# A change to a kernel

A Trainium2 kernel in raw Bass. Each change is traced through the code before it is run; then its result is given, and at the end why.

## The inputs

From the reference program:

~~~python
kernel_name = 'mk_conv_preact_d2_conv_nchw256_140a3e'
~~~

The reference program's inputs, by name, type and shape:

~~~text
x: float32 [1, 256, 96, 96]
L0_conv_Wq: float32 [256, 256]
L0_conv_bq: float32 [256]
L0_conv_Wk: float32 [256, 256]
L0_conv_bk: float32 [256]
L0_conv_Wv: float32 [256, 256]
L0_conv_bv: float32 [256]
L1_conv_weight_matrix: float32 [2304, 256]
~~~

## The kernel

This version passes the check below. Parts that the changes do not touch are left out, as marked.

~~~python
from contextlib import ExitStack
import numpy as np
import concourse.bass as bass
from concourse import mybir
ALU = mybir.AluOpType
ACT = mybir.ActivationFunctionType
AX = mybir.AxisListType
F32 = mybir.dt.float32
F32R = mybir.dt.float32r
BF16 = mybir.dt.bfloat16
U16 = mybir.dt.uint16
P = 128
C, H, W = 256, 96, 96
HALVES = C // P
PIX = H * W
TILES = PIX // P
CHUNK = 512
CHUNKS = PIX // CHUNK
CT = CHUNK // P
PAIRS = CHUNKS // 2
GROUPS = 32
GC = C // GROUPS
MODS = 8
NB = 25
QCOLS = C * W // P
ROUND = 2.0 ** 23
LOADS = 6
LOADW = PIX // LOADS
# ... lines 29 to 38 stand in the diff
        b = (b + 0x7FF + ((b >> 12) & 1)) & 0xFFFFF000
        return b.astype(np.uint32).view(np.float32)
    def bf16_bits(a):
        b = a.astype(np.float32).view(np.uint32).astype(np.uint64)
        return ((b + 0x7FFF + ((b >> 16) & 1)) >> 16).astype(np.uint16)
# ... lines 44 to 51 left out
    rest = fwd
    for part in range(3):
        bits = bf16_bits(rest)
        table[:, part, :NB] = bits
        rest = rest - bf16_value(bits)
# ... lines 57 to 65 left out
    for part, g in enumerate((prod(eh, ew) - prod(oh, ow), prod(eh, ow) + prod(oh, ew))):
        hi = f32r(g)
        lo = f32r(g - hi)
# ... lines 69 to 80 left out
def peeled(eng, count, body):
    body(0, True)
    with eng.Fori(1, count) as i:
        body(i, False)
def build(nc, x, wqT, bq, wvT, bv, wconv, forward, inverse, consts, out):
    ctx = ExitStack()
    with ctx:
        def sb(name, shape, dt=F32):
# ... lines 89 to 150 stand in the diff
        s_prep = sem("prep_done")
        s_ident = sem("bf16_identities")
        s_gps = sem("group_psum")
        s_gin = sem("group_in")
        s_var = sem("variance_ready")
        s_std = sem("std_ready")
        s_norm = sem("norm_ready")
        s_xn = sem("xn_ready")
        s_ext = sem("extrema_ready")
        s_qz = sem("level_scale_ready")
        s_abs, s_level, s_near, s_quant = (sem(n) for n in (
            "abs_ready", "level_ready", "nearest_ready", "quantised"))
        s_T, s_qT, s_dft = sem("transposed"), sem("qT_ready"), sem("sums_added")
        s_v, s_vout = sem("v_product"), sem("v_ready")
        s_ssb, s_stack_ps, s_stack = (sem(n) for n in ("sums_copied", "sums_stacked_psum", "sums_stacked"))
        s_field, s_sq, s_pow, s_fq = (sem(n) for n in (
            "field_ready", "squares_ready", "power_ready", "fq_ready"))
# ... lines 168 to 178 stand in the diff
                for i in range(LOADS):
                    sp.dma_start(xn[:, a, i * LOADW:(i + 1) * LOADW],
                                 x[a * P:(a + 1) * P, i * LOADW:(i + 1) * LOADW]).then_inc(s_x[a][i], 16)
                if a == 0:
                    sp.dma_start(cst[:, :], consts).then_inc(s_cst, 16)
            sp.dma_start(fwd_u16, forward.rearrange("p t k -> p (t k)")).then_inc(s_fwd, 16)
            sp.dma_start(wv_sb, wvT.rearrange("(a p) o -> p a o", p=P)).then_inc(s_wv, 16)
            sp.dma_start(wq_sb[:, :, :], wqT.rearrange("(a p) o -> p a o", p=P)).then_inc(s_wq, 16)
            sp.dma_start(bv_sb[:, :], bv).then_inc(s_bias, 16)
            sp.wait_ge(s_prep, 3)
# ... lines 189 to 207 stand in the diff
        @block.gpsimd
        def _(pool):
# ... lines 210 to 219 stand in the diff
            with pool.Fori(0, PAIRS) as i:
                for u in range(2):
                    pool.wait_ge(s_xr[u], 16 * (i + 1))
                    for a in range(HALVES):
# ... lines 224 to 233 stand in the diff
                act.wait_ge(s_var, n)
                act.activation(gn_t[:, 4, lo:hi], gn_t[:, 3, lo:hi], ACT.Sqrt).then_inc(s_std, 1)
            def normalise(a):
                act.wait_ge(s_norm, a + 1)
                with act.Fori(0, LOADS) as c:
                    v = xn[:, a, bass.ds(c * LOADW, LOADW)]
# ... lines 240 to 311 stand in the diff
                        act.wait_ge(s_mT, 2 * i + u - 1)
                    src = mask_px[:, bass.ds((2 * i + u) * CT * MODS, CT * MODS)].rearrange(
                        "p (t g k) -> p t g k", t=CT, g=1).broadcast_to([P, CT, P // MODS, MODS])
                    act.activation(mask_rep[:, u], src, ACT.Copy).then_inc(s_rep, 1)
            act.wait_ge(s_mask, 1)
# ... lines 317 to 329 stand in the diff
                pe.wait_ge(s_gin, 2 * n + 1)
                pe.matmul(small_ps[:, 8 * n:8 * n + hi - lo], group_mean, mv[:, lo:hi, 0],
                          start=True, stop=True).then_inc(s_gps, 1)
                pe.wait_ge(s_gin, 2 * n + 2)
# ... lines 334 to 405 stand in the diff
                    o = query_ps[:, 2 * u + t // 2, (t % 2) * C:(t % 2 + 1) * C]
                    for a in range(HALVES):
                        pe.matmul(o, fq[:, u, a, t * P:(t + 1) * P], wq_sb[:, a, :], start=a == 0, stop=False)
                    last = pe.matmul(o, ones_b[:, :], bq_parts[:, :], start=False, stop=True)
                last.then_inc(s_query, 1)
            pe.wait_ge(s_stack, 1)
            pe.wait_ge(s_wq, 16)
            pe.wait_ge(s_vout, 2 * CHUNKS)
# ... lines 414 to 426 left out
            def mask_transposes(i, first):
                for u in range(2):
                    pe.wait_ge(s_rep, 2 * i + u + 1)
                    if not first:
                        pe.wait_ge(s_gain, 4 * i + 2 * u - 2)
                    for t in range(CT):
                        last = pe.transpose(mask_ps[u][:, t * P:(t + 1) * P],
                                            mask_rep[:, u, t].rearrange("p g k -> p (g k)"), ident)
# ... lines 435 to 461 stand in the diff
            def step(ins):
                steps[0] += 1
                ins.then_inc(dve_step, 1)
                dve.wait_ge(dve_step, steps[0])
            def group_norm(layer, n, lo, hi):
                w = hi - lo
                row = [gn_t[:, j, lo:hi] for j in range(8)]
                for a in range(lo, hi):
                    ins = dve.bn_aggr(mv[:, a, :], stats[:, a].rearrange("p c s -> p (c s)"))
                ins.then_inc(s_gin, 1)
# ... lines 472 to 477 left out
                dve.tensor_tensor(row[2], row[2], mv[:, lo:hi, 1], ALU.add).then_inc(s_gin, 1)
# ... lines 479 to 488 left out
                dve.scalar_tensor_tensor(nbias[:, layer, lo:hi], row[1], -1.0, rstd[:, layer, lo:hi],
                                         ALU.mult, ALU.mult).then_inc(s_norm, 1)
            def half_stats(a):
                for i in range(LOADS):
                    dve.wait_ge(s_x[a][i], 16)
                    for j in range(LOADW // CHUNK):
                        ins = dve.bn_stats(stats[:, a, i * (LOADW // CHUNK) + j],
                                           xn[:, a, i * LOADW + j * CHUNK:i * LOADW + (j + 1) * CHUNK])
                step(ins)
            def extrema(a):
                with dve.Fori(0, LOADS) as c:
                    dve.wait_ge(s_xn, c + (1 + a * LOADS))
# ... lines 501 to 503 left out
                dve.wait_ge(s_ext, 2 * LOADS * (a + 1))
                z = [qz[:, j, a:a + 1] for j in range(6)]
                step(dve.tensor_reduce(z[0], ext[:, 0, 0:LOADS], AX.X, ALU.max))
                step(dve.tensor_reduce(z[1], ext[:, 1, 0:LOADS], AX.X, ALU.min))
                step(dve.tensor_tensor(z[2], z[0], z[1], ALU.subtract))
                step(dve.reciprocal(z[5], z[2]))
# ... lines 510 to 524 stand in the diff
            group_norm(0, 1, 1, 2)
            for j, sign in enumerate((1.0, -1.0)):
                ins = dve.tensor_scalar(ident_b[:, j], ident, sign, None, ALU.mult)
            ins.then_inc(s_ident, 1)
# ... lines 529 to 533 left out
            dve.wait_ge(s_bias, 16 * 4)
            for part in range(3):
                rows = slice(part * SBLK, part * SBLK + 1)
                src = bq_rows if part == 0 else bq_rest
                step(dve.tensor_copy(bq_cast[:, :], src[0:SK, :]))
# ... lines 539 to 568 stand in the diff
            for r in range(1, MODS * TILES // QCOLS):
                step(dve.tensor_tensor(qmax[:, 0:QCOLS], qmax[:, 0:QCOLS], qmax[:, r * QCOLS:(r + 1) * QCOLS],
                                       ALU.max))
            by_tile = mask_px.rearrange("p (t k) -> p k t", k=MODS)
            for k in range(MODS):
                t = 0
                while t < TILES:
                    col = (TILES * k + t) % QCOLS
                    n = min(TILES - t, QCOLS - col)
                    ins = dve.tensor_copy(by_tile[:, k, t:t + n], qmax[:, col:col + n])
                    t += n
            ins.then_inc(s_mask, 1)
            def gain(i, u, a):
                v = value[:, a, chunk(i, u)]
                dve.scalar_tensor_tensor(v, mask_ps[u][:, :], 1.0, v, ALU.add, ALU.mult).then_inc(s_gain, 1)
            def x1_stats(i, u):
                for a in range(HALVES):
                    dve.wait_ge(s_x1, 4 * i + 2 * u + a + 1)
                    dve.bn_stats(stats[:, a, bass.ds(2 * i + u, 1)].rearrange("p o s -> p (o s)"),
                                 value[:, a, chunk(i, u)]).then_inc(s_stat2, 1)
# ... lines 589 to 598 left out
            gains(PAIRS - 1, 1)
            x1_stats(PAIRS - 1, 0)
# ... lines 601 to 612 stand in the diff
    forward, inverse = frequency_tables()
    arrays = {
        "x": np.ascontiguousarray(np.asarray(x).reshape(C, PIX)),
        "wqT": np.ascontiguousarray(np.asarray(L0_conv_Wq).T),
# ... lines 617 to 623 stand in the diff
    }
    nc = bacc.Bacc("TRN2", target_bir_lowering=False, num_devices=1)
    aps = {n: nc.dram_tensor(n, a.shape, mybir.dt.from_np(a.dtype), kind="ExternalInput").ap()
           for n, a in arrays.items()}
    out = nc.dram_tensor("out", (C, PIX), F32, kind="ExternalOutput").ap()
# ... lines 629 to 631 left out
~~~

## The check

Each version is built for the chip and then run in the instruction-level simulator with its race detector on. The run must end, and the outputs must be finite and agree with the reference within bounds. A version can fail by a data race, a semaphore race, a deadlock, NaN or inf, wrong values, a read of memory that it has not written, or a refusal by the build. The simulator fills memory that was never written with NaN and refuses most reads of bytes that still belong to an earlier tile.

## Change 1, to the kernel above

~~~diff
--- before.py
+++ after.py
@@ -29,10 +29,16 @@
 EPS = 1e-5
 SBLK = 32
 SK = 3 * SBLK
-HP, WP = H + 2, W + 2
-CR = 4
+NK = 3 * HALVES
+POS = 6
+WT = 4
+CR = 16
+TR = CR // WT
 CCH = H // CR
 CW = CR * W
+XR = CR + 2
+VS = 3
+YS = 20
 def frequency_tables():
     def f32r(a):
         b = a.astype(np.float32).view(np.uint32).astype(np.uint64)
@@ -89,62 +95,72 @@
             return ctx.enter_context(nc.sbuf_tensor(name, shape, dt))
         def sem(name):
             return ctx.enter_context(nc.semaphore(name))
-        region_a = sb("region_a", [P, HALVES * HP * WP])
-        xn = region_a[:, 0:HALVES * PIX].rearrange("p (a n) -> p a n", a=HALVES)
-        padded = region_a[:, :].rearrange("p (a h w) -> p a h w", a=HALVES, h=HP)
         value = sb("value", [P, HALVES, PIX])
-        region_w = sb("region_w", [P, HALVES * 9 * C])
-        wc = region_w[:, :].rearrange("p (a t o) -> p a t o", a=HALVES, t=9)
+        rstd = sb("rstd", [P, 2, HALVES])
+        nbias = sb("nbias", [P, 2, HALVES])
+        zeros = sb("zeros", [P, HALVES, W])
+        front = ExitStack()
+        def fb(name, shape, dt=F32):
+            return front.enter_context(nc.sbuf_tensor(name, shape, dt))
+        with nc.sbuf_tensor("xn", [P, HALVES, PIX], F32) as xn:
+            pass
+        u_w = sb("u_w", [P, NK, POS, 2, C], F32R)
+        region_w = fb("region_w", [P, NK * 3 * C + 2 * MODS * TILES])
         fwd_words = TILES * SK // 2
         fwd_u16 = region_w[:, 0:fwd_words].bitcast(U16)
         fwd_sb = region_w[:, 0:fwd_words].bitcast(BF16)
-        qmax = region_w[:, fwd_words:fwd_words + MODS * TILES]
-        mask_px = region_w[:, fwd_words + MODS * TILES:fwd_words + 2 * MODS * TILES]
-        scratch = sb("scratch", [P, 6144])
-        absx = scratch[:, 0:1024].rearrange("p (u n) -> p u n", u=2)
-        level = scratch[:, 1024:2048].rearrange("p (u n) -> p u n", u=2)
-        nearest = scratch[:, 2048:2560].bitcast(BF16).rearrange("p (u n) -> p u n", u=2)
-        above = scratch[:, 2560:3072].bitcast(BF16).rearrange("p (u n) -> p u n", u=2)
-        qT = scratch[:, 3072:3584].bitcast(BF16).rearrange("p (u n) -> p u n", u=2)
-        wv_sb = scratch[:, 5632:6144].rearrange("p (a o) -> p a o", a=HALVES)
-        bq_rows = scratch[:, 3584:3840]
-        bq_rest = scratch[:, 3840:4096]
-        sums_sb = scratch[:, 4096:4352]
-        table_ring = sb("table_ring", [SK, 2, 2, CHUNK], F32R)
-        sq_re = scratch[:, 0:1024].rearrange("p (u n) -> p u n", u=2)
-        sq_im = scratch[:, 1024:2048].rearrange("p (u n) -> p u n", u=2)
+        raw = region_w[:, 0:NK * 3 * C].rearrange("p (n r o) -> p n r o", n=NK, r=3)
+        qmax = region_w[:, NK * 3 * C:NK * 3 * C + MODS * TILES]
+        mask_px = region_w[:, NK * 3 * C + MODS * TILES:]
+        bq_rows = region_w[:, fwd_words:fwd_words + C]
+        bq_rest = region_w[:, fwd_words + C:fwd_words + 2 * C]
+        sums_sb = region_w[:, fwd_words + 2 * C:fwd_words + 3 * C]
+        scratch = fb("scratch", [P, 4096])
+        absx = scratch[:, 0:1024]
+        level = scratch[:, 1024:2048]
+        nearest = scratch[:, 2048:2560].bitcast(BF16)
+        above = scratch[:, 2560:3072].bitcast(BF16)
+        qT = scratch[:, 3072:3584].bitcast(BF16)
+        wv_sb = scratch[:, 3584:4096].rearrange("p (a o) -> p a o", a=HALVES)
+        table_ring = fb("table_ring", [SK, 2, 2, CHUNK], F32R)
+        sq_re = scratch[:, 0:1024]
+        sq_im = scratch[:, 1024:2048]
         fq = scratch[:, 2048:4096].rearrange("p (u a n) -> p u a n", u=2, a=HALVES)
+        w_tmp = fb("w_tmp", [P, 3, C])
         x_ring = scratch[:, 0:2048].rearrange("p (u a n) -> p u a n", u=2, a=HALVES)
         mask_rep = scratch[:, 2048:3072].rearrange("p (u t g k) -> p u t g k", u=2, t=CT, k=MODS)
-        wq_sb = sb("wq_sb", [P, HALVES, C])
-        cst = sb("cst", [P, 2 * P + SK])
+        wq_sb = fb("wq_sb", [P, HALVES, C])
+        cst = fb("cst", [P, 2 * P + SK])
         ident, group_mean, stacker = cst[:, 0:P], cst[:, P:2 * P], cst[0:SK, 2 * P:2 * P + SK]
-        ident_b = sb("ident_b", [P, 2, P], BF16)
-        ones_b = sb("ones_b", [SK, P], BF16)
-        bq_parts = sb("bq_parts", [SK, C], BF16)
-        bq_cast = sb("bq_cast", [SK, C], BF16)
-        stacked = sb("stacked", [SK, C], F32R)
-        bv_sb = sb("bv_sb", [P, HALVES])
-        stats = sb("stats", [P, HALVES, CHUNKS, 6])
-        mv = sb("mv", [P, HALVES, 2])
-        gn_t = sb("gn_t", [P, 8, HALVES])
-        rstd = sb("rstd", [P, 2, HALVES])
-        nbias = sb("nbias", [P, 2, HALVES])
-        ext = sb("ext", [P, 2, CHUNKS])
-        qz = sb("qz", [P, 6, HALVES])
-        banks = [ctx.enter_context(nc.psum_tensor(f"bank{i}", [P, CHUNK], F32)) for i in range(4)]
-        quad = ctx.enter_context(nc.psum_tensor("quad", [P, 4, CHUNK], F32))
-        qT_ps = banks[0:2]
-        sums_ps = banks[2]
-        small_ps = banks[3]
-        v_ps = quad
-        field_ps = banks
-        query_ps = quad
-        mask_ps = banks[0:2]
-        conv_ps = quad
+        ident_b = fb("ident_b", [P, 2, P], BF16)
+        ones_b = fb("ones_b", [SK, P], BF16)
+        bq_parts = fb("bq_parts", [SK, C], BF16)
+        bq_cast = fb("bq_cast", [SK, C], BF16)
+        stacked = fb("stacked", [SK, C], F32R)
+        bv_sb = fb("bv_sb", [P, HALVES])
+        stats = fb("stats", [P, HALVES, CHUNKS, 6])
+        mv = fb("mv", [P, HALVES, 2])
+        gn_t = fb("gn_t", [P, 8, HALVES])
+        ext = fb("ext", [P, 2, LOADS])
+        qz = fb("qz", [P, 6, HALVES])
+        front.close()
+        v_ring = sb("v_ring", [P, VS, 2, TR, HALVES, W + 2], F32R)
+        xc = sb("xc", [P, XR, HALVES, W])
+        t_buf = sb("t_buf", [P, 2, TR, HALVES * W])
+        v_buf = sb("v_buf", [P, 2, TR, HALVES * W])
+        odd_b = sb("odd_b", [P, HALVES, TR, W])
+        sum_b = sb("sum_b", [P, HALVES, TR, W])
+        psum = ctx.enter_context(nc.psum_tensor("psum", [P, 8, CHUNK], F32))
+        qT_ps = psum[:, 0:2]
+        v_ps = psum[:, 4:6]
+        sums_ps = psum[:, 6]
+        small_ps = psum[:, 7]
+        field_ps = psum[:, 0:4].rearrange("p (f a) n -> p f a n", f=2)
+        query_ps = psum[:, 4:8]
+        mask_ps = [psum[:, 0], psum[:, 1]]
         s_x = [[sem(f"x_in{a}_{i}") for i in range(LOADS)] for a in range(HALVES)]
-        s_cst, s_wv, s_bias, s_fwd, s_wq, s_wc = (sem(n) for n in (
-            "cst_in", "wv_in", "bias_in", "fwd_in", "wq_in", "wconv_in"))
+        s_cst, s_wv, s_bias, s_fwd, s_wq = (sem(n) for n in (
+            "cst_in", "wv_in", "bias_in", "fwd_in", "wq_in"))
         s_table = [sem("table_in0"), sem("table_in1")]
         s_xr = [sem("x_again0"), sem("x_again1")]
         dve_step = sem("dve_step")
@@ -168,11 +184,22 @@
         s_query, s_qmax = sem("query_ready"), sem("query_reduced")
         s_mask, s_rep, s_mT = sem("mask_ready"), sem("mask_spread"), sem("mask_transposed")
         s_gain, s_x1, s_stat2 = sem("gained"), sem("x1_ready"), sem("x1_counted")
-        s_pad, s_rows = sem("pad_zero"), sem("rows_normalised")
-        s_conv, s_out_sb, s_stored = sem("conv_ready"), sem("out_ready"), sem("out_stored")
+        s_raw, s_wstep = sem("raw_in"), sem("weight_step")
+        s_zero, s_halo, s_xc = sem("zeros_ready"), sem("halo_ready"), sem("chunk_rows_ready")
+        s_t, s_vt, s_hi, s_lo = (sem(n) for n in ("transform_step", "transformed", "hi_ready", "lo_ready"))
+        s_m, s_e, s_sd, s_y = (sem(n) for n in ("product_ready", "product_copied", "sum_diff_ready", "rows_added"))
+        s_stored = sem("out_stored")
         block = ctx.enter_context(nc.Block())
         def chunk(i, u):
             return bass.ds((2 * i + u) * CHUNK, CHUNK)
+        def pair(i):
+            return bass.ds(2 * i * CHUNK, 2 * CHUNK)
+        def transformed(p):
+            return v_buf[:, p % 2].rearrange("p t (k w) -> p (t k) w", w=W)
+        def split_part(p, part):
+            return v_ring[:, p % VS, part, :, :, 1:W + 1].rearrange("p t k w -> p (t k) w")
+        def product(p, m):
+            return psum[:, (HALVES * p + m) % 6, 0:TR * W].rearrange("p (t w) -> p t w", w=W)
         @block.sync
         def _(sp):
             for a in range(HALVES):
@@ -189,19 +216,20 @@
             for r in range(3):
                 sp.dma_start(bq_rows[r * SBLK:r * SBLK + 1, :], bq.rearrange("(a n) -> a n", a=1)
                              ).then_inc(s_bias, 16)
+            sp.wait_ge(s_dft, 2 * PAIRS)
+            sp.wait_ge(s_stack_ps, 1)
+            sp.dma_start(region_w[:, 0:NK * 3 * C].rearrange("p (a n) -> p a n", a=HALVES),
+                         wconv.rearrange("(a p) n -> p a n", p=P)).then_inc(s_raw, 16)
             def x_again(i, first):
                 for u in range(2):
                     if not first:
                         sp.wait_ge(s_x1, 4 * i + 2 * u - 2)
                     sp.dma_start(x_ring[:, u], x.rearrange("(a p) n -> p a n", p=P)[:, :, chunk(i, u)]
                                  ).then_inc(s_xr[u], 16)
-            sp.wait_ge(s_fq, 2 * CHUNKS)
+            sp.wait_ge(s_fq, CHUNKS)
             peeled(sp, PAIRS, x_again)
-            sp.wait_ge(s_rep, CHUNKS)
-            sp.dma_start(wc.rearrange("p a t o -> p a (t o)"),
-                         wconv.rearrange("(a p) n -> p a n", p=P)).then_inc(s_wc, 16)
             with sp.Fori(0, CCH) as i:
-                sp.wait_ge(s_out_sb, 2 * i + 2)
+                sp.wait_ge(s_y, YS * i + YS)
                 sp.dma_start(out.rearrange("(a p) n -> p a n", p=P)[:, :, bass.ds(i * CW, CW)],
                              value[:, :, bass.ds(i * CW, CW)]).then_inc(s_stored, 16)
             sp.wait_ge(s_stored, 16 * CCH)
@@ -210,10 +238,11 @@
             pool.memset(bq_rows[0:SK, :], 0.0).then_inc(s_prep, 1)
             pool.memset(ones_b[:, :], 1.0).then_inc(s_prep, 1)
             pool.memset(bq_parts[:, :], 0.0).then_inc(s_prep, 1)
+            pool.memset(zeros[:, :, :], 0.0).then_inc(s_zero, 1)
             def table(i, first):
                 for u in range(2):
                     if not first:
-                        pool.wait_ge(s_field, 4 * i + 2 * u - 2)
+                        pool.wait_ge(s_field, 2 * i + u - 1)
                     pool.dma_start(table_ring[:, u], inverse[:, bass.ds(2 * i + u, 1)].rearrange(
                         "k o f n -> k (o f) n")).then_inc(s_table[u], 16)
             peeled(pool, PAIRS, table)
@@ -224,10 +253,10 @@
                         pool.wait_ge(s_gain, 4 * i + 2 * u + a + 1)
                         v = value[:, a, chunk(i, u)]
                         pool.tensor_tensor(v, v, x_ring[:, u, a], ALU.add).then_inc(s_x1, 1)
-            pool.memset(padded[:, :, 0, :], 0.0).then_inc(s_pad, 1)
-            pool.memset(padded[:, :, HP - 1, :], 0.0).then_inc(s_pad, 1)
-            pool.memset(padded[:, :, 1:HP - 1, 0:1], 0.0).then_inc(s_pad, 1)
-            pool.memset(padded[:, :, 1:HP - 1, WP - 1:WP], 0.0).then_inc(s_pad, 1)
+            pool.wait_ge(s_norm, 3)
+            for col in (0, W + 1):
+                pool.memset(v_ring[:, :, :, :, :, col:col + 1].rearrange("p s l t k c -> p (s l t k) c").bitcast(F32), 0.0
+                            ).then_inc(s_zero, 1)
         @block.scalar
         def _(act):
             def std(n, lo, hi):
@@ -240,72 +269,51 @@
                     act.activation(v, v, ACT.Identity, bias=nbias[:, 0, a:a + 1],
                                    scale=rstd[:, 0, a:a + 1]).then_inc(s_xn, 1)
             def levels(a, n, i, first):
-                for u in range(2):
-                    if not first:
-                        act.wait_ge(s_level, 2 * n + u - 1)
-                    act.activation(absx[:, u], xn[:, a, chunk(i, u)], ACT.Abs).then_inc(s_abs, 1)
-                for u in range(2):
-                    act.wait_ge(s_abs, 2 * n + u + 1)
-                    if not first:
-                        act.wait_ge(s_quant, 2 * n + u - 1)
-                    act.activation(level[:, u], absx[:, u], ACT.Relu, bias=qz[:, 4, a:a + 1],
-                                   scale=qz[:, 3, a:a + 1]).then_inc(s_level, 1)
-            def qT_copy(n, first):
-                for u in range(2):
-                    act.wait_ge(s_T, 2 * n + u + 1)
-                    if not first:
-                        act.wait_ge(s_dft, 2 * n + u - 1)
-                    act.activation(qT[:, u], qT_ps[u][:, :], ACT.Copy).then_inc(s_qT, 1)
-            def v_copy(i):
-                for u in range(2):
-                    act.wait_ge(s_v, 2 * i + u + 1)
-                    for m in range(HALVES):
-                        act.activation(value[:, m, chunk(i, u)], v_ps[:, 2 * u + m], ACT.Identity,
-                                       bias=bv_sb[:, m:m + 1]).then_inc(s_vout, 1)
+                if not first:
+                    act.wait_ge(s_level, n)
+                act.activation(absx, xn[:, a, pair(i)], ACT.Abs).then_inc(s_abs, 1)
+                act.wait_ge(s_abs, n + 1)
+                if not first:
+                    act.wait_ge(s_quant, n)
+                act.activation(level, absx, ACT.Relu, bias=qz[:, 4, a:a + 1],
+                               scale=qz[:, 3, a:a + 1]).then_inc(s_level, 1)
+            def v_copy(c):
+                for m in range(HALVES):
+                    act.wait_ge(s_v, 2 * c + m + 1)
+                    act.activation(value[:, m, bass.ds(c * CHUNK, CHUNK)], v_ps[:, m],
+                                   ACT.Identity, bias=bv_sb[:, m:m + 1]).then_inc(s_vout, 1)
             std(1, 0, 1)
             normalise(0)
             std(2, 1, 2)
             normalise(1)
+            act.wait_ge(s_bias, 16 * 4)
             act.wait_ge(s_qz, 1)
             levels(0, 0, 0, True)
-            levels(0, 1, 1, False)
-            qT_copy(0, True)
-            with act.Fori(2, PAIRS) as i:
+            v_copy(0)
+            with act.Fori(1, PAIRS) as i:
                 levels(0, i, i, False)
-                qT_copy(i - 1, False)
-            qT_copy(PAIRS - 1, False)
+                v_copy(i)
             act.wait_ge(s_qz, 2)
-            act.wait_ge(s_bias, 16 * 4)
-            levels(1, PAIRS, 0, False)
-            with act.Fori(1, PAIRS) as i:
+            with act.Fori(0, PAIRS) as i:
                 levels(1, i + PAIRS, i, False)
-                v_copy(i - 1)
-                qT_copy(i + (PAIRS - 1), False)
-            v_copy(PAIRS - 1)
-            qT_copy(2 * PAIRS - 1, False)
-            def squares(n, a, first=False):
-                act.wait_ge(s_field, n + 1)
-                act.activation(sq_im[:, a], field_ps[2 * a + 1][:, :], ACT.Square).then_inc(s_sq, 1)
-                if not first:
-                    act.wait_ge(s_fq, n - 1)
-                act.activation(sq_re[:, a], field_ps[2 * a][:, :], ACT.Square).then_inc(s_sq, 1)
-            def root(i, u, a, first):
-                act.wait_ge(s_pow, 4 * i + 2 * u + a + 1)
-                if not first:
-                    act.wait_ge(s_query, 2 * i + u - 1)
-                act.activation(fq[:, u, a], sq_re[:, a], ACT.Sqrt).then_inc(s_fq, 1)
-            def moduli(i, first, last=False):
+                v_copy(i + PAIRS)
+            def modulus(i, first):
                 for u in range(2):
-                    for a in range(HALVES):
-                        root(i, u, a, first)
-                        if u == 0 or not last:
-                            squares(4 * i + 2 * u + a + 2, a)
-            squares(0, 0, True)
-            squares(1, 1, True)
-            moduli(0, True)
-            with act.Fori(1, PAIRS - 1) as i:
-                moduli(i, False)
-            moduli(PAIRS - 1, False, True)
+                    c = 2 * i + u
+                    act.wait_ge(s_field, c + 1)
+                    if not (first and u == 0):
+                        act.wait_ge(s_pow, c)
+                    act.activation(sq_im, field_ps[:, 1].rearrange("p a n -> p (a n)"), ACT.Square
+                                   ).then_inc(s_sq, 1)
+                    if not (first and u == 0):
+                        act.wait_ge(s_fq, c)
+                    act.activation(sq_re, field_ps[:, 0].rearrange("p a n -> p (a n)"), ACT.Square
+                                   ).then_inc(s_sq, 1)
+                    act.wait_ge(s_pow, c + 1)
+                    if not first:
+                        act.wait_ge(s_query, c - 1)
+                    act.activation(fq[:, u].rearrange("p a n -> p (a n)"), sq_re, ACT.Sqrt).then_inc(s_fq, 1)
+            peeled(act, PAIRS, modulus)
             def spread(i, first):
                 for u in range(2):
                     if not first:
@@ -317,13 +325,50 @@
             peeled(act, PAIRS, spread)
             std(3, 0, 2)
             act.wait_ge(s_norm, 3)
-            act.wait_ge(s_pad, 4)
-            with act.Fori(0, CCH) as i:
-                for a in range(HALVES):
-                    act.activation(padded[:, a, bass.ds(i * CR + 1, CR), 1:W + 1],
-                                   value[:, a, bass.ds(i * CW, CW)].rearrange("p (h w) -> p h w", w=W),
-                                   ACT.Identity, bias=nbias[:, 1, a:a + 1],
-                                   scale=rstd[:, 1, a:a + 1]).then_inc(s_rows, 1)
+            act.wait_ge(s_zero, 3)
+            def rows(c, lo, n):
+                for k in range(HALVES):
+                    src = value[:, k, bass.ds(c * CW + (lo - 1) * W, n * W)]
+                    act.activation(xc[:, lo:lo + n, k, :], src.rearrange("p (h w) -> p h w", w=W), ACT.Identity,
+                                   bias=nbias[:, 1, k:k + 1], scale=rstd[:, 1, k:k + 1]).then_inc(s_xc, 1)
+            def next_rows(c, last=False):
+                act.wait_ge(s_vt, POS * c)
+                act.activation(xc[:, 0:2], xc[:, CR:XR], ACT.Copy).then_inc(s_halo, 1)
+                act.wait_ge(s_halo, c + 1)
+                if last:
+                    act.activation(xc[:, XR - 1], zeros[:, :, :], ACT.Copy).then_inc(s_halo, 1)
+                rows(c, 2, CR - 1 if last else CR)
+            def hi(c, p, first=False):
+                q = POS * c + p
+                act.wait_ge(s_vt, q + 1)
+                if not (first and p < VS):
+                    act.wait_ge(s_m, 2 * q - 2 * VS + 2)
+                act.activation(split_part(p, 0), transformed(p), ACT.Copy).then_inc(s_hi, 1)
+            def copy_product(i, p, first):
+                for m in range(HALVES):
+                    act.wait_ge(s_m, 2 * (POS * i + p) + m + 1)
+                    if p == 3 or not first:
+                        act.wait_ge(s_y, YS * i + (8 if p == 3 else 0))
+                    act.activation(odd_b[:, m], product(p, m), ACT.Copy).then_inc(s_e, 1)
+            def conv_copies(i, first=False, before_last=False, last=False):
+                for p in range(POS):
+                    if p in (2, 4):
+                        copy_product(i, p - 1, first)
+                    if p < POS - 2:
+                        hi(i, p + 2, first)
+                    elif not last:
+                        hi(i + 1, p + 2 - POS)
+                    if p == 2 and not last:
+                        next_rows(i + 1, before_last)
+            act.activation(xc[:, 0], zeros[:, :, :], ACT.Copy).then_inc(s_halo, 1)
+            rows(0, 1, XR - 1)
+            hi(0, 0, True)
+            hi(0, 1, True)
+            conv_copies(0, first=True)
+            with act.Fori(1, CCH - 2) as i:
+                conv_copies(i)
+            conv_copies(CCH - 2, before_last=True)
+            conv_copies(CCH - 1, last=True)
         @block.tensor
         def _(pe):
             def group_sums(n, lo, hi):
@@ -334,72 +379,70 @@
                 pe.matmul(small_ps[:, 8 * n + 4:8 * n + 4 + hi - lo], group_mean, gn_t[:, 2, lo:hi],
                           start=True, stop=True).then_inc(s_gps, 1)
             def transposes(n, first):
-                for u in range(2):
-                    pe.wait_ge(s_quant, 2 * n + u + 1)
+                pe.wait_ge(s_quant, n + 1)
+                if not first:
+                    pe.wait_ge(s_qT, n)
+                for t in range(2 * CT):
+                    o = qT_ps[:, t // CT, t % CT * P:(t % CT + 1) * P]
+                    pe.matmul(o, nearest[:, t * P:(t + 1) * P], ident_b[:, 0, :], start=True, stop=False)
+                    last = pe.matmul(o, above[:, t * P:(t + 1) * P], ident_b[:, 1, :], start=False, stop=True)
+                last.then_inc(s_T, 1)
+            def sums(a, n, i, start=False, stop=False):
+                pe.wait_ge(s_qT, n + 1)
+                for t in range(2 * CT):
+                    last = pe.matmul(sums_ps[0:SK, a * P:(a + 1) * P],
+                                     fwd_sb[:, bass.ds((2 * i * CT + t) * SK, SK)],
+                                     qT[:, t * P:(t + 1) * P],
+                                     start=start and t == 0, stop=stop and t == 2 * CT - 1)
+                last.then_inc(s_dft, 1)
+            def v_product(c, first):
+                for m in range(HALVES):
                     if not first:
-                        pe.wait_ge(s_qT, 2 * n + u - 1)
-                    for t in range(CT):
-                        o = qT_ps[u][:, t * P:(t + 1) * P]
-                        pe.matmul(o, nearest[:, u, t * P:(t + 1) * P], ident_b[:, 0, :], start=True, stop=False)
-                        last = pe.matmul(o, above[:, u, t * P:(t + 1) * P], ident_b[:, 1, :],
-                                         start=False, stop=True)
-                    last.then_inc(s_T, 1)
-            def sums(a, n, i, start=False, stop=False):
-                for u in range(2):
-                    pe.wait_ge(s_qT, 2 * n + u + 1)
-                    for t in range(CT):
-                        last = pe.matmul(sums_ps[0:SK, a * P:(a + 1) * P],
-                                         fwd_sb[:, bass.ds(((2 * i + u) * CT + t) * SK, SK)],
-                                         qT[:, u, t * P:(t + 1) * P],
-                                         start=start and u == 0 and t == 0,
-                                         stop=stop and u == 1 and t == CT - 1)
-                    last.then_inc(s_dft, 1)
-            def v_product(i, first):
-                for u in range(2):
-                    for m in range(HALVES):
-                        if not first:
-                            pe.wait_ge(s_vout, 4 * i + 2 * u + m - 3)
-                        for k in range(HALVES):
-                            last = pe.matmul(v_ps[:, 2 * u + m], wv_sb[:, k, m * P:(m + 1) * P],
-                                             xn[:, k, chunk(i, u)], start=k == 0, stop=k == HALVES - 1)
+                        pe.wait_ge(s_vout, 2 * c + m - 1)
+                    for k in range(HALVES):
+                        last = pe.matmul(v_ps[:, m], wv_sb[:, k, m * P:(m + 1) * P],
+                                         xn[:, k, bass.ds(c * CHUNK, CHUNK)], start=k == 0, stop=k == HALVES - 1)
                     last.then_inc(s_v, 1)
             pe.wait_ge(s_cst, 16)
             group_sums(0, 0, 1)
             group_sums(1, 1, 2)
             pe.wait_ge(s_ident, 1)
             pe.wait_ge(s_fwd, 16)
-            transposes(0, True)
-            transposes(1, False)
-            sums(0, 0, 0, start=True)
-            with pe.Fori(2, PAIRS) as i:
-                transposes(i, False)
-                sums(0, i - 1, i - 1)
-            sums(0, PAIRS - 1, PAIRS - 1, stop=True)
             pe.wait_ge(s_wv, 16)
             pe.wait_ge(s_xn, 2 * LOADS)
             v_product(0, True)
-            transposes(PAIRS, False)
+            transposes(0, True)
             v_product(1, False)
-            transposes(PAIRS + 1, False)
-            sums(1, PAIRS, 0, start=True)
+            sums(0, 0, 0, start=True)
+            transposes(1, False)
             with pe.Fori(2, PAIRS) as i:
                 v_product(i, False)
+                sums(0, i - 1, i - 1)
+                transposes(i, False)
+            v_product(PAIRS, False)
+            sums(0, PAIRS - 1, PAIRS - 1, stop=True)
+            transposes(PAIRS, False)
+            v_product(PAIRS + 1, False)
+            sums(1, PAIRS, 0, start=True)
+            transposes(PAIRS + 1, False)
+            with pe.Fori(2, PAIRS) as i:
+                v_product(i + PAIRS, False)
+                sums(1, i + (PAIRS - 1), i - 1)
                 transposes(i + PAIRS, False)
-                sums(1, i + (PAIRS - 1), i - 1)
             sums(1, 2 * PAIRS - 1, PAIRS - 1, stop=True)
             pe.wait_ge(s_ssb, 1)
             pe.matmul(small_ps[0:SK, 0:C], stacker, sums_sb[0:SK, :], start=True, stop=True).then_inc(s_stack_ps, 1)
             def fields(i, u, first):
                 pe.wait_ge(s_table[u], 16 * (i + 1))
-                for a in range(HALVES):
+                for part in (1, 0):
                     if not first:
-                        pe.wait_ge(s_sq, 8 * i + 4 * u + 2 * a - 2)
-                    for part in range(2):
-                        last = pe.matmul(field_ps[2 * a + part][:, :], stacked[:, a * P:(a + 1) * P],
+                        pe.wait_ge(s_sq, 4 * i + 2 * u - part)
+                    for a in range(HALVES):
+                        last = pe.matmul(field_ps[:, part, a], stacked[:, a * P:(a + 1) * P],
                                          table_ring[:, u, part], start=True, stop=True)
-                    last.then_inc(s_field, 1)
+                last.then_inc(s_field, 1)
             def query(i, u, first):
-                pe.wait_ge(s_fq, 4 * i + 2 * u + 2)
+                pe.wait_ge(s_fq, 2 * i + u + 1)
                 if not first:
                     pe.wait_ge(s_qmax, 2 * i + u - 1)
                 for t in range(CT):
@@ -435,27 +478,26 @@
                     last.then_inc(s_mT, 1)
             peeled(pe, PAIRS, mask_transposes)
             group_sums(2, 0, 2)
-            def conv(i, u, first, rows):
-                pe.wait_ge(s_rows, rows)
-                for m in range(HALVES):
-                    if not first:
-                        pe.wait_ge(s_out_sb, 4 * i + 2 * u + m - 3)
-                    for k in range(HALVES):
-                        for tap in range(9):
-                            last = pe.matmul(conv_ps[:, 2 * u + m, 0:CW], wc[:, k, tap, m * P:(m + 1) * P],
-                                             padded[:, k, bass.ds((2 * i + u) * CR + tap // 3, CR),
-                                                    tap % 3:tap % 3 + W],
-                                             start=k == 0 and tap == 0, stop=k == HALVES - 1 and tap == 8)
-                    last.then_inc(s_conv, 1)
-            pe.wait_ge(s_wc, 16)
-            pe.wait_ge(s_pad, 4)
-            conv(0, 0, True, 4)
-            conv(0, 1, True, 6)
-            with pe.Fori(1, CCH // 2 - 1) as i:
-                conv(i, 0, False, 4 * i + 4)
-                conv(i, 1, False, 4 * i + 6)
-            conv(CCH // 2 - 1, 0, False, 2 * CCH)
-            conv(CCH // 2 - 1, 1, False, 2 * CCH)
+            def conv(i, first):
+                for p in range(POS):
+                    pe.wait_ge(s_lo, POS * i + p + 1)
+                    for m in range(HALVES):
+                        if p in (3, 5):
+                            pe.wait_ge(s_sd, 8 * i + (3 if p == 3 else 7) + m)
+                        elif p == 4:
+                            pe.wait_ge(s_e, 4 * i + m + 1)
+                        elif p == 0 and not first:
+                            pe.wait_ge(s_e, 4 * i - 1 + m)
+                        elif not first:
+                            pe.wait_ge(s_y, YS * i - (3 if p == 1 else 1) + m)
+                        for n in range(NK):
+                            for j, (wl, vl) in enumerate(((0, 0), (0, 1), (1, 0))):
+                                last = pe.matmul(product(p, m).rearrange("p t w -> p (t w)"),
+                                                 u_w[:, n, p, wl, m * P:(m + 1) * P],
+                                                 v_ring[:, p % VS, vl, :, n // 3, n % 3:n % 3 + W],
+                                                 start=n == 0 and j == 0, stop=n == NK - 1 and j == 2)
+                        last.then_inc(s_m, 1)
+            peeled(pe, CCH, conv)
         @block.vector
         def _(dve):
             steps = [0]
@@ -510,15 +552,16 @@
                 step(dve.tensor_scalar(z[3], z[5], 255.0 * (1.0 + 2.0 ** -22), None, ALU.mult))
                 dve.scalar_tensor_tensor(z[4], z[1], -1.0, z[3], ALU.mult, ALU.mult).then_inc(s_qz, 1)
             def quantise(n, first):
-                for u in range(2):
-                    dve.wait_ge(s_level, 2 * n + u + 1)
-                    if not first:
-                        dve.wait_ge(s_T, 2 * n + u - 1)
-                    dve.tensor_scalar(nearest[:, u], level[:, u], ROUND, -ROUND, ALU.add, ALU.add
-                                      ).then_inc(s_near, 1)
-                for u in range(2):
-                    dve.wait_ge(s_near, 2 * n + u + 1)
-                    dve.tensor_tensor(above[:, u], level[:, u], nearest[:, u], ALU.is_lt).then_inc(s_quant, 1)
+                dve.wait_ge(s_level, n + 1)
+                if not first:
+                    dve.wait_ge(s_T, n)
+                dve.tensor_scalar(nearest, level, ROUND, -ROUND, ALU.add, ALU.add).then_inc(s_near, 1)
+                dve.wait_ge(s_near, n + 1)
+                dve.tensor_tensor(above, level, nearest, ALU.is_lt).then_inc(s_quant, 1)
+                dve.wait_ge(s_T, n + 1)
+                if not first:
+                    dve.wait_ge(s_dft, n)
+                dve.tensor_copy(qT, qT_ps.rearrange("p b n -> p (b n)")).then_inc(s_qT, 1)
             half_stats(0)
             group_norm(0, 0, 0, 1)
             half_stats(1)
@@ -539,30 +582,86 @@
                 step(dve.tensor_copy(bq_parts[rows, :], bq_cast[rows, :]))
                 if part < 2:
                     step(dve.tensor_tensor(bq_rest[0:SK, :], src[0:SK, :], bq_cast[:, :], ALU.subtract))
-            dve.wait_ge(s_dft, 4 * PAIRS)
+            dve.wait_ge(s_dft, 2 * PAIRS)
             dve.tensor_copy(sums_sb[0:SK, :], sums_ps[0:SK, 0:C]).then_inc(s_ssb, 1)
             dve.wait_ge(s_stack_ps, 1)
             step(dve.tensor_copy(stacked[:, :], small_ps[0:SK, 0:C]))
             lo = slice(2 * SBLK, SK)
             dve.tensor_tensor(stacked[lo, :], small_ps[lo, 0:C], stacked[lo, :].bitcast(F32), ALU.subtract
                               ).then_inc(s_stack, 1)
-            def power(n, a):
-                dve.wait_ge(s_sq, 2 * n + 2)
-                dve.tensor_tensor(sq_re[:, a], sq_re[:, a], sq_im[:, a], ALU.add).then_inc(s_pow, 1)
+            def power(c):
+                dve.wait_ge(s_sq, 2 * c + 2)
+                dve.tensor_tensor(sq_re, sq_re, sq_im, ALU.add).then_inc(s_pow, 1)
+            wa, wb, wd = w_tmp[:, 0], w_tmp[:, 1], w_tmp[:, 2]
+            STEPS = 18
+            def weights(n, part):
+                def g(r):
+                    return raw[:, bass.ds(n, 1), r].rearrange("p o c -> p (o c)")
+                def u(p, l):
+                    return u_w[:, bass.ds(n, 1), p, l].rearrange("p o c -> p (o c)")
+                def rest(p, exact):
+                    return dve.tensor_tensor(u(p, 1), exact, u(p, 0).bitcast(F32), ALU.subtract)
+                def after(k):
+                    dve.wait_ge(s_wstep, n * STEPS + k)
+                def last_unit():
+                    if not (isinstance(n, int) and n == 0):
+                        dve.wait_ge(s_wstep, n * STEPS)
+                if part == 0:
+                    last_unit()
+                    dve.tensor_tensor(wa, g(0), g(2), ALU.add).then_inc(s_wstep, 1)
+                    dve.scalar_tensor_tensor(wb, g(2), 4.0, g(0), ALU.mult, ALU.add).then_inc(s_wstep, 1)
+                    dve.tensor_copy(u(4, 0), g(0)).then_inc(s_wstep, 1)
+                    dve.tensor_copy(u(5, 0), g(2)).then_inc(s_wstep, 1)
+                elif part == 1:
+                    after(1)
+                    dve.tensor_tensor(wd, wa, g(1), ALU.add).then_inc(s_wstep, 1)
+                    after(4)
+                    rest(4, g(0)).then_inc(s_wstep, 1)
+                    rest(5, g(2)).then_inc(s_wstep, 1)
+                    after(5)
+                    dve.tensor_tensor(wa, wa, g(1), ALU.subtract).then_inc(s_wstep, 1)
+                    dve.tensor_copy(u(0, 0), wd).then_inc(s_wstep, 1)
+                elif part == 2:
+                    after(8)
+                    dve.tensor_copy(u(1, 0), wa).then_inc(s_wstep, 1)
+                    after(9)
+                    rest(0, wd).then_inc(s_wstep, 1)
+                    after(10)
+                    rest(1, wa).then_inc(s_wstep, 1)
+                    after(11)
+                    dve.scalar_tensor_tensor(wd, g(1), 2.0, wb, ALU.mult, ALU.add).then_inc(s_wstep, 1)
+                    after(13)
+                    dve.scalar_tensor_tensor(wb, g(1), -2.0, wb, ALU.mult, ALU.add).then_inc(s_wstep, 1)
+                else:
+                    after(13)
+                    dve.tensor_copy(u(2, 0), wd).then_inc(s_wstep, 1)
+                    after(14)
+                    dve.tensor_copy(u(3, 0), wb).then_inc(s_wstep, 1)
+                    after(15)
+                    rest(2, wd).then_inc(s_wstep, 1)
+                    after(16)
+                    rest(3, wb).then_inc(s_wstep, 1)
             def query_max(i, u):
                 dve.wait_ge(s_query, 2 * i + u + 1)
                 src = query_ps[:, 2 * u:2 * u + 2, :].rearrange("p b (t c k) -> p k (b t) c", t=2, k=MODS)
                 dst = qmax.rearrange("p (k t) -> p k t", k=MODS)[:, :, bass.ds((2 * i + u) * CT, CT)]
                 dve.tensor_reduce(dst, src, AX.X, ALU.max).then_inc(s_qmax, 1)
-            power(0, 0)
-            power(1, 1)
-            with dve.Fori(0, PAIRS - 1) as i:
+            def query_pair(i, unit=None):
                 for u in range(2):
-                    for a in range(HALVES):
-                        power(4 * i + 2 * u + a + 2, a)
+                    power(2 * i + u + 1)
+                    if unit is not None:
+                        weights(unit, 2 * u)
                     query_max(i, u)
-            for a in range(HALVES):
-                power(4 * (PAIRS - 1) + a + 2, a)
+                    if unit is not None:
+                        weights(unit, 2 * u + 1)
+            power(0)
+            dve.wait_ge(s_raw, 16)
+            query_pair(0, 0)
+            with dve.Fori(1, NK) as i:
+                query_pair(i, i)
+            with dve.Fori(NK, PAIRS - 1) as i:
+                query_pair(i)
+            power(2 * PAIRS - 1)
             query_max(PAIRS - 1, 0)
             query_max(PAIRS - 1, 1)
             dve.wait_ge(s_qmax, CHUNKS)
@@ -601,12 +700,103 @@
             x1_stats(PAIRS - 1, 1)
             dve.wait_ge(s_stat2, 2 * CHUNKS)
             group_norm(1, 2, 0, 2)
-            with dve.Fori(0, CCH // 2) as i:
-                for u in range(2):
+            def transform(c, p):
+                d = [xc[:, j:j + WT * (TR - 1) + 1:WT].rearrange("p t k w -> p t (k w)") for j in range(6)]
+                v, t1, t2 = v_buf[:, p % 2], t_buf[:, 0], t_buf[:, 1]
+                steps = (2, 2, 4, 4, 5, 6)[p]
+                first = isinstance(c, int) and c == 0
+                if p == 0:
+                    dve.wait_ge(s_xc, 2 * c + 2)
+                if p in (0, 2, 4, 5) and not (first and p == 0):
+                    dve.wait_ge(s_vt, POS * c + p)
+                if p == 0:
+                    dve.scalar_tensor_tensor(t1, d[2], -4.0, d[4], ALU.mult, ALU.add).then_inc(s_t, 1)
+                    dve.scalar_tensor_tensor(t2, d[1], -4.0, d[3], ALU.mult, ALU.add).then_inc(s_t, 1)
+                elif p == 2:
+                    dve.tensor_tensor(t1, d[4], d[2], ALU.subtract).then_inc(s_t, 1)
+                    dve.tensor_tensor(t2, d[3], d[1], ALU.subtract).then_inc(s_t, 1)
+                elif p == 4:
+                    dve.scalar_tensor_tensor(t1, d[2], -5.0, d[4], ALU.mult, ALU.add).then_inc(s_t, 1)
+                elif p == 5:
+                    dve.scalar_tensor_tensor(t2, d[3], -5.0, d[5], ALU.mult, ALU.add).then_inc(s_t, 1)
+                dve.wait_ge(s_t, POS * c + steps)
+                if not (first and p < 2):
+                    dve.wait_ge(s_lo, POS * c + p - 1)
+                if p == 0:
+                    ins = dve.tensor_tensor(v, t1, t2, ALU.add)
+                elif p == 1:
+                    ins = dve.tensor_tensor(v, t1, t2, ALU.subtract)
+                elif p in (2, 3):
+                    ins = dve.scalar_tensor_tensor(v, t2, 2.0 if p == 2 else -2.0, t1, ALU.mult, ALU.add)
+                else:
+                    ins = dve.scalar_tensor_tensor(v, d[p - 4], 4.0, t1 if p == 4 else t2, ALU.mult, ALU.add)
+                ins.then_inc(s_vt, 1)
+            def split(c, p):
+                dve.wait_ge(s_hi, POS * c + p + 1)
+                dve.tensor_tensor(split_part(p, 1), transformed(p), split_part(p, 0).bitcast(F32), ALU.subtract
+                                  ).then_inc(s_lo, 1)
+            def out_rows(i, m, j, n=1):
+                v = value[:, m, bass.ds(i * CW, CW)].rearrange("p (t j w) -> p j t w", j=WT, w=W)
+                return v[:, j:j + 2 * n - 1:2]
+            def add(i, m, j, term, factor):
+                dst = out_rows(i, m, j).rearrange("p j t w -> p (j t) w")
+                dve.scalar_tensor_tensor(dst, term, factor, dst, ALU.mult, ALU.add).then_inc(s_y, 1)
+            def take(i, p, first=False):
+                if p in (1, 3):
+                    base = 8 * i + (0 if p == 1 else 4)
                     for m in range(HALVES):
-                        dve.wait_ge(s_conv, 4 * i + 2 * u + m + 1)
-                        o = value[:, m, bass.ds((2 * i + u) * CW, CW)]
-                        dve.tensor_tensor(o, o, conv_ps[:, 2 * u + m, 0:CW], ALU.add).then_inc(s_out_sb, 1)
+                        dve.wait_ge(s_e, 4 * i + (p - 1) + m + 1)
+                        if not (first and p == 1):
+                            dve.wait_ge(s_y, YS * i + (0 if p == 1 else 8))
+                        dve.tensor_tensor(sum_b[:, m], product(p - 1, m), odd_b[:, m], ALU.add
+                                          ).then_inc(s_sd, 1)
+                    for m in range(HALVES):
+                        dve.wait_ge(s_sd, base + m + 1)
+                        dve.tensor_tensor(odd_b[:, m], product(p - 1, m), odd_b[:, m], ALU.subtract
+                                          ).then_inc(s_sd, 1)
+                if p == 1:
+                    for m in range(HALVES):
+                        dve.wait_ge(s_sd, base + m + 3)
+                        for j, term in ((0, sum_b), (1, odd_b)):
+                            for jj in (j, j + 2):
+                                add(i, m, jj, term[:, m], -1.0 / 6.0)
+                elif p == 3:
+                    for m in range(HALVES):
+                        dve.wait_ge(s_sd, base + m + 3)
+                        add(i, m, 0, sum_b[:, m], 1.0 / 24.0)
+                        add(i, m, 2, sum_b[:, m], 4.0 / 24.0)
+                        add(i, m, 1, odd_b[:, m], 2.0 / 24.0)
+                        add(i, m, 3, odd_b[:, m], 8.0 / 24.0)
+                elif p in (4, 5):
+                    for m in range(HALVES):
+                        dve.wait_ge(s_m, 2 * (POS * i + p) + m + 1)
+                        dve.wait_ge(s_y, YS * i + 16)
+                        add(i, m, 0 if p == 4 else 3, product(p, m), 0.25 if p == 4 else 1.0)
+            def conv_steps(i, first=False, last=False):
+                for p in range(POS):
+                    if p < 3:
+                        transform(i, p + 3)
+                    elif not last:
+                        transform(i + 1, p - 3)
+                    if p == 0:
+                        if not first:
+                            take(i - 1, POS - 1)
+                    else:
+                        take(i, p - 1, first)
+                    if p < POS - 2:
+                        split(i, p + 2)
+                    elif not last:
+                        split(i + 1, p + 2 - POS)
+            transform(0, 0)
+            transform(0, 1)
+            split(0, 0)
+            transform(0, 2)
+            split(0, 1)
+            conv_steps(0, first=True)
+            with dve.Fori(1, CCH - 1) as i:
+                conv_steps(i)
+            conv_steps(CCH - 1, last=True)
+            take(CCH - 1, POS - 1)
 def kernel(x, L0_conv_Wq, L0_conv_bq, L0_conv_Wk, L0_conv_bk, L0_conv_Wv, L0_conv_bv, L1_conv_weight_matrix):
     import concourse.bacc as bacc
     from concourse.bass_utils import run_bass_kernel_spmd
@@ -617,7 +807,8 @@
         "bq": np.asarray(L0_conv_bq),
         "wvT": np.ascontiguousarray(np.asarray(L0_conv_Wv).T),
         "bv": np.ascontiguousarray(np.asarray(L0_conv_bv).reshape(HALVES, P).T),
-        "wconv": np.ascontiguousarray(np.asarray(L1_conv_weight_matrix).reshape(C, 9 * C)),
+        "wconv": np.ascontiguousarray(
+            np.asarray(L1_conv_weight_matrix).reshape(C, 3, 3, C).transpose(0, 2, 1, 3).reshape(C, 9 * C)),
         "forward": forward,
         "inverse": inverse,
         "consts": small_constants(),
~~~

### Trace

1. Hunks in order.
   - Constants: CR 16, TR 4, CCH 6, CW 1536, NK 6, POS 6, VS 3, YS 20.
   - Memory: `xn` is opened and closed, then `u_w` follows. The `front` buffers are closed, then `v_ring`, `xc`, `t_buf`, `v_buf`, `odd_b`, `sum_b` follow. PSUM becomes one tensor of 8 banks.
   - Sync: a raw weight DMA after `s_dft` and `s_stack_ps`; output waits on `s_y`.
   - Pool: `zeros`, a new table wait, and memsets of the pad columns.
   - ScalarE: whole-pair levels, v copies per chunk, `modulus`, row building, `hi`, `copy_product`.
   - TensorE: whole-pair transposes and sums, `fields`, a six-position convolution in F32R.
   - VectorE: `qT` copy, `power`, `weights`, `transform`, `split`, `take`.
   - Host: the weights are transposed to (in, kw, kh, out).

2. Space. `value` is 73728 B, `u_w` 6·6·2·256·4 = 73728 B, exactly the size of `xn`. `front` is 23040+16384+8192+3072+2048+1408+512+256+512+512+1024 plus about 1050, near 58010 B. With `zeros` the total is about 206300 B. The Trainium skill's SBUF page gives about 208 KiB (212992 B) usable, so it fits. The later buffers total 51072 B, so they end inside `wq_sb`, before `cst` and `stats`.

3. Does `u_w` overwrite `xn` too early? VectorE writes it only after `dve.wait_ge(s_raw, 16)`. Sync issues that DMA after `s_stack_ps`, which TensorE raises after v_product(17). ScalarE's `xn` reads feed the quantisation whose sums precede that matmul. The same DMA covers `fwd`, `bq_rows`, `bq_rest` and `sums_sb`; their last readers precede `s_ssb` or are that matmul. `qmax` starts at word 4608, just past `raw`.

4. Do `v_ring` and `xc` land on live front data? Pool waits `s_norm` 3 before touching `v_ring`, and ScalarE waits `s_norm` 3 and `s_zero` 3 before `xc`. The third `s_norm` follows all `s_stat2`, hence all gains, mask transposes and x1 additions. `mask_px`, `mask_rep`, `x_ring`, `table_ring` and `wq_sb` have no later reader.

5. First phase. quantise(n) needs `s_T` n for the old levels, then `s_T` n+1 and `s_dft` n for `qT`. TensorE runs sums(n-1) before transposes(n), so quantise(1) gets `s_dft` 1 and `s_T` 2 without a circle. v_product(c) waits `s_vout` 2c+m-1, the copy of the same bank one chunk back. Chunks run 0..8 and 9..17. `s_dft` ends at 18 = 2·PAIRS and `s_vout` at 36 = 2·CHUNKS. Sums for a=1 start only after a=0 stops, so clearing bank 6's bits loses nothing. Where VectorE calls `quantise` is left out.

6. Modulus phase. fields(c) waits `s_sq` 2c-1 for the imaginary banks 2,3 and 2c for the real banks 0,1. These match the order of the two squares. The second square waits `s_fq` c, and the root waits `s_pow` c+1 and `s_query` c-1. power runs 0, 1..16 and 17; query_max(c) follows power(c+1), while query(c) needs only query_max(c-2). No cycle shows. Query banks 6,7 formerly held sums and the stack; `s_stack` precedes their reuse. The loop calling `fields` is left out.

7. `weights` steps: 4 in part 0, 5..9 in part 1, 10..14 in part 2, 15..18 in part 3. `wd` is rewritten at 13 after(11), past its readers 9 and 11. `wb` is rewritten at 14 after(13). The next unit waits 18n. Each reads data already counted.

8. Arithmetic. `raw` is (a·3+kw, kh, o), and the matmul uses n//3 as the half and n%3 as the column. The vertical transform is the six-input, four-output one: p=0 gives -4d1-4d2+d3+d4, p=3 gives 2d1-d2-2d3+d4, p=4 gives 4d0-5d2+d4. The filters are g0+g1+g2, g0-g1+g2, g0±2g1+4g2, g0, g2, with factors -1/6, 1/24, 1/4, 1. Output row 3 gets -(m0-m1)/6 + 8(m2-m3)/24 + m5. The algebra agrees.

9. Rows. Chunk c's `xc[lo]` is image row 16c+lo-1. The halo copy moves slots 16,17 to 0,1, counted by `s_halo` c+1 before the slots are overwritten. Slices reach j+12 ≤ 17. Could normalisation read a row already added to? rows(c) reads up to row 16c+16, while VectorE adds to chunk c+1 only after products that follow `s_xc` of c+1. The last slot 17 comes from `zeros`.

10. Rings. transform q waits `s_lo` q-1, so the split of q-2 has finished with that `v_buf` half. hi(q) waits `s_m` 2q-4, both products of q-3, the old user of slot q%3. For q=3 that is 2; for q=6 it is 8. `split` follows `s_hi`, so it inherits the wait. `t1`,`t2` are rewritten only after `s_vt` counts their readers, and `s_t` reaches 2,4,5,6 per chunk.

11. Banks repeat after three positions. p=3 waits `s_sd` 8i+3+m, the differences reading banks 0,1. p=4 waits `s_e` 4i+m+1; p=5 waits `s_sd` 8i+7+m. Next chunk's p=0 waits `s_e` 4i-1+m, p=1 `s_y` 20i-3+m, p=2 `s_y` 20i-1+m. Adds number 8, 8, 2, 2, so 17,18 and 19,20 are the right ones. For i=1 these are 3, 17 and 19.

12. Do the three engines circle? Chunk 0: split(0,3) needs hi(0,3), which needs product 0 only. take(0,1) needs `s_e`, which ScalarE raises after product 1. next_rows(1) needs `s_vt` 6, from transform(0,5), issued before take(0,1). transform(1,0) then gets `s_xc` 4. take(0,3) needs product 3, released by `s_sd` 3 and 4. hi(1,2) needs `s_m` 12, product 5, which needs `s_sd` 8. Each is issued earlier. In chunk 3 the counts of `s_vt`, `s_m`, `s_y`, `s_sd` and `s_e` shift evenly by 6, 12, 20, 8 and 4; in chunk 5 `last` omits every reference to chunk 6.

13. Accumulating adds: take p=3 waits `s_y` 20i+8 and p=4,5 wait 20i+16, so writes to the same row are ordered. `odd_b` is overwritten by ScalarE only at 20i or 20i+8. The store waits 20i+20.

14. Operands. One PSUM input per VectorE instruction, N = 384 in one bank, Pool touches only SBUF, and both convolution operands are F32R. The pad memset goes through `.bitcast(F32)`, and zero is exact either way. The Trainium skill does not say whether a builder check objects.

15. No fault was found. The riskiest access is the reuse of `v_ring` slots and product banks across chunks, closed by `act.wait_ge(s_m, 2 * q - 2 * VS + 2)` and the per-bank waits in `conv`. The expected result is a pass, with some doubt left for a builder refusal and the omitted loops.

Verdict before the run: it passes the check (chance of passing: 82 in 100).

### Result

The version passed the check.

## Why change 1 passed

A near version failed with a data race:

~~~text
RaceCondition: Single-core race (core 0)
READ(w_tmp) without proper synchronization with prior op WRITE(w_tmp) which is DVE instruction #171, but this READ is only synchronized with DVE instructions through #169.
Prior Instruction I-2034 : DVE TensorTensor wait:S[weight_step]>=1 out=[dt.float32@w_tmp_set+512:[[768, 128], [1, 256]]] in=[dt.float32@w_tmp_set:[[768, 128], [1, 256]], dt.float32@region_w_set+256:[[5760, 128], [1, 256]]] op=AluOpType.add  update:S[weight_step]++1
Current Instruction I-2039 : DVE TensorCopy out=[dt.float32r@u_w_set:[[18432, 128], [1, 256]]] in=[dt.float32@w_tmp_set+512:[[768, 128], [1, 256]]]  update:S[weight_step]++1
~~~

From that version to this one:

~~~diff
--- before.py
+++ after.py
@@ -619,4 +619,5 @@
                     rest(4, g(0)).then_inc(s_wstep, 1)
                     rest(5, g(2)).then_inc(s_wstep, 1)
+                    after(5)
                     dve.tensor_tensor(wa, wa, g(1), ALU.subtract).then_inc(s_wstep, 1)
                     dve.tensor_copy(u(0, 0), wd).then_inc(s_wstep, 1)
@@ -630,4 +631,5 @@
                     after(11)
                     dve.scalar_tensor_tensor(wd, g(1), 2.0, wb, ALU.mult, ALU.add).then_inc(s_wstep, 1)
+                    after(13)
                     dve.scalar_tensor_tensor(wb, g(1), -2.0, wb, ALU.mult, ALU.add).then_inc(s_wstep, 1)
                 else:
~~~

One place easy to break is the scratch reuse in `weights`. `wd`, written by step 5 with only `after(1)` in front, is read by the copy into `u(0, 0)`, step 9. The only other wait between them is `after(4)`, which does not cover step 5. `after(5)` in part 1 does: it orders that read, and orders the in-place rewrite of `wa` (step 8) behind step 5, which reads `wa`.

The near version lacked it. Its message names this pair: TensorTensor I-2034 writes `w_tmp_set+512`, which is `wd`, and TensorCopy I-2039 reads it into `u_w`, synchronized only through #169 where #171 was needed. The wait value `weight_step>=1` puts it in unit 0.

The second line, `after(13)` in part 2, orders the rewrite of `wb` (step 14) behind step 13, which reads `wb`. That removal alone is not run.

The rule comes from the message: program order on VectorE does not count as synchronization for a read after a write. The rewrite of `wa` by step 8, which comes earlier and was unwaited too, is not what it reports. The Trainium skill's VectorE page likewise says a same-engine read-after-write is not safe by itself, but it measured that one intervening VectorE operation removes the stale read. Three stand between here, so harm on the chip from the near version is not shown.

The trace in hindsight. Step 7 decided it: it counts the `weights` steps as 4, 9, 14 and 18 and checks the waits in front of the rewrites of `wd` and `wb`, "`wb` is rewritten at 14 after(13)" among them. Its closing "Each reads data already counted" is true, but it names step 9 only as a reader that the rewrite of `wd` must follow. It names neither `after(5)`, which orders that read behind the write by step 5, the pair the near version raced on, nor the rewrite of `wa` at step 8.

The space sums, 51072 B included, the `s_m` values 2, 8 and 12 and the bank waits 3, 17 and 19 recount correctly.

The result settles step 14's doubt that a builder check might object to the bitcast memset. Steps 5 and 6 left the `quantise` and `fields` loops unseen; the run passed with them.

To carry over. When a change adds a chain of VectorE steps through a few reused scratch rows, check for each read and each overwrite that a semaphore wait reaches the count of the last writer or reader of that row, since for a read after a write the checker took no order from the shared engine; for an overwrite no run here shows it.
